# A change to a kernel

A Trainium2 kernel in Tile. Each change is traced through the code before it is run; then its result is given, and at the end why.

## The inputs

The reference program's inputs, by name, type and shape:

~~~text
L0_attn_hidden_states: float32 [4, 256, 512]
L0_attn_Wq: float32 [4096, 512]
L0_attn_Wk: float32 [1024, 512]
L0_attn_Wv: float32 [1024, 512]
L0_attn_Wo: float32 [512, 4096]
L0_attn_Wg: float32 [4096, 512]
L0_attn_Win: float32 [32, 512]
L0_attn_dt_bias: float32 [32]
L0_attn_A_log_bias: float32 [32]
L0_attn_gnorm_w: float32 [128]
L0_ffn_router_weight: float32 [64, 512]
L0_ffn_router_bias: float32 [64]
L0_ffn_expert_bias: float32 [64, 512]
L1_attn_in_proj_w: float32 [18560, 512]
L1_attn_conv_w: float32 [10240, 1, 4]
L1_attn_conv_b: float32 [10240]
L1_attn_dt_bias: float32 [128]
L1_attn_A_log: float32 [128]
L1_attn_D: float32 [128]
L1_attn_norm_w: float32 [8192]
L1_attn_out_proj_w: float32 [512, 8192]
L1_ffn_A: float32 [64, 16, 512]
L1_ffn_B: float32 [64, 512, 16]
L1_ffn_Wr: float32 [64, 512]
~~~

## The kernel

This version passes the check below. Parts that the changes do not touch are left out, as marked.

~~~python
from contextlib import ExitStack
from itertools import islice
import numpy as np
import concourse.bass as bass
import concourse.tile as tile
from concourse import mybir
from concourse.masks import make_identity
from concourse._compat import with_exitstack
F32 = mybir.dt.float32
F32R = mybir.dt.float32r
AF = mybir.ActivationFunctionType
ALU = mybir.AluOpType
AX = mybir.AxisListType
PSUM = bass.MemoryType.PSUM
P = 128
NB, SEQ, HID = 4, 256, 512
NT = NB * SEQ // P
KC = HID // P
HT = NT // 2
FREE = HT * P
EPS = 1e-5
GONE = -30000.0
YB = 3
LONE1, FIRST3, LONE3 = 3, 1, 2
PUMP = 1
AHEAD = 0
BANK1, BANK3 = "o", "x"
LATE = (0, 3)
STEP1 = "K S0 W T S1 S2 W G0 G1 K C K P U A0 K W P A1 T P P Q0 N0 W W N1 Q1 T T W K D F".split()
SIDE1 = "S0 W G0 T P K C W W P P W S1 K G1 S2 U P A0 N0 A1 P Q0 T W T F W N1 K Q1 T T D W W".split()
STEP3 = "W T0 M0 B I0 W I1 T1 O0 G0 W W O1 W M1 W P O2 W W G1 P W O3 D0 D1 W W".split()
SIDE3 = "T0 I0 I1 M0 P B P P O0 W O1 G0 T1 G1 W W P M1 O2 O3 W P W P D0 D1 E E".split()
def mid(ap, n):
    return ap.unsqueeze(1).to_broadcast([ap.shape[0], n, ap.shape[1]])
def last(ap, n):
    return ap.unsqueeze(2).to_broadcast([ap.shape[0], ap.shape[1], n])
class Ctx:
    pass
def constants(k, tc, pool):
    nc = tc.nc
    k.ident = pool.tile([P, P], F32, name="ident")
    make_identity(nc, k.ident)
    k.upper = pool.tile([P, P], F32, name="upper")
    nc.gpsimd.memset(k.upper, 1.0)
    nc.gpsimd.affine_select(
        out=k.upper, in_=k.upper, compare_op=ALU.is_ge, fill=0.0, base=0,
        pattern=[[1, P]], channel_multiplier=-1,
    )
    k.lower = pool.tile([P, P], F32, name="lower")
    nc.gpsimd.memset(k.lower, 1.0)
    nc.gpsimd.affine_select(
        out=k.lower, in_=k.lower, compare_op=ALU.is_gt, fill=0.0, base=0,
        pattern=[[-1, P]], channel_multiplier=1,
    )
    k.ones = pool.tile([P, 1], F32, name="ones")
    nc.gpsimd.memset(k.ones, 1.0)
    k.mean = pool.tile([P, P], F32R, name="mean")
    nc.vector.tensor_scalar(k.mean, k.ident, 0.0, 1.0 / P, ALU.mult, ALU.add)
    k.eps = pool.tile([P, 1], F32, name="eps")
    nc.gpsimd.memset(k.eps, EPS)
    k.neghalf = pool.tile([P, 4], F32, name="neghalf")
    nc.gpsimd.memset(k.neghalf, -0.5)
def moments(k, tc, t, tag):
    nc = tc.nc
    stats = k.small([P, 6], f"stats_{tag}_{t}", "ln_stats")
    nc.vector.bn_stats(stats, k.x[t])
    mv = k.small([P, 2], f"mv_{tag}_{t}", "ln_mv", 6)
    nc.vector.bn_aggr(mv, stats)
    rstd = k.small([P, 1], f"rstd_{tag}_{t}", "ln_rstd", 6)
    nc.gpsimd.tensor_scalar_add(rstd, mv[:, 1:2], EPS)
    nc.gpsimd.tensor_tensor(rstd, rstd, k.neghalf[:, 0:1], ALU.pow)
    return mv[:, 0:1], rstd
def centre(k, tc, t, of, tag, into="xn"):
    bufs = 1 if into == "xn" else 2
    xn = k.wk.tile([P, HID], F32, tag=into, name=f"xn_{tag}_{t}", bufs=bufs)
    tc.nc.vector.tensor_scalar(xn, k.x[t], *of, ALU.subtract, ALU.mult)
    return xn
def turned(k, tc, xn, name):
    ps = k.psum.tile([P, KC, P], F32, tag=k.bank, name=f"ps_{name}")
    for c in range(KC):
        tc.nc.tensor.transpose(ps[:, c, :], xn[:, c * P:(c + 1) * P], k.ident)
    return ps
def normalize(k, tc, half, tag, into=("xn",)):
# ... lines 84 to 88 left out
    yield
    for at, t in enumerate(tiles):
        xn = xns[at]
        ps = turned(k, tc, xn, f"xn_{tag}_{t}")
        hi, lo = (part[:, :, at * P:at * P + P] for part in k.xs[half])
        nc.scalar.copy(hi, ps)
        nc.vector.tensor_tensor(lo, ps, hi.bitcast(F32), ALU.subtract)
        if at + ahead < HT:
            xns.append(centre(k, tc, tiles[at + ahead], of[at + ahead], tag, into[at % ahead]))
        yield
def split(k, tc, w, name, tag, scale=None, late=False):
    nc = tc.nc
    n = w.shape[1]
    bufs = 3 if tag == "w" else 2
    hi = k.wp.tile([P, 2, HID], F32R, tag=tag + "h", name=f"{name}_h", bufs=bufs)[:, 0:n, :]
    lo = k.wp.tile([P, 2, HID], F32R, tag=tag + "l", name=f"{name}_l", bufs=bufs)[:, 0:n, :]
    if scale is None:
        high = nc.scalar.copy(hi, w)
        if late:
            tc.keep_in_program_order(high)
        nc.gpsimd.tensor_tensor(lo, w, hi.bitcast(F32), ALU.subtract)
    else:
        for i in range(n):
            high = nc.scalar.activation(hi[:, i, :], w[:, i, :], AF.Copy, scale=scale[i])
            nc.vector.scalar_tensor_tensor(
                lo[:, i, :], w[:, i, :], scale[i], hi[:, i, :].bitcast(F32),
                ALU.mult, ALU.subtract,
            )
            if late:
                tc.keep_in_program_order(high)
    return hi, lo
class Weights:
    def __init__(self, k, tc):
        self.k, self.tc = k, tc
        self.all, self.at, self.due = [], 0, -1
    def add(self, src, name, tag, scale=None):
        n = len(self.all)
        one = Ctx()
        one.src, one.name, one.tag, one.scale, one.raw = src, name, tag, scale, None
        self.all.append(one)
        def parts():
            self.until(n)
            return one.parts
        parts.n = n
        return parts
    def load(self, n):
        if n < len(self.all) and self.all[n].raw is None:
            one = self.all[n]
            one.raw = self.k.wp.tile([P, 2, HID], F32, tag="raw", name=f"raw_{one.name}")
            self.tc.nc.sync.dma_start(one.raw, one.src)
    def until(self, n):
        while self.at <= n:
            one = self.all[self.at]
            self.load(self.at)
            one.parts = split(self.k, self.tc, one.raw, one.name, one.tag, one.scale, self.at in LATE)
            one.raw = one
            self.at += 1
            self.load(self.at)
            self.load(self.at + 1)
    def step(self):
        if self.at <= self.due:
            self.until(self.at)
def chunk(w, n):
    return [part[:, n, :].rearrange("p (c m) -> p c m", c=KC) for part in w]
def proj(k, tc, w, half, name, tag="x"):
    bufs = 1 if tag in "ty" else 2
    ps = k.psum.tile([P, FREE], F32, tag=tag, name=f"ps_{name}", bufs=bufs)
    x = k.xs[half]
    terms = [(w[0], x[0]), (w[0], x[1]), (w[1], x[0])]
    for c in range(KC):
        for n, (a, b) in enumerate(terms):
            tc.nc.tensor.matmul(
                ps, a[:, c, :], b[:, c, :], start=(c == 0 and n == 0), stop=(c == KC - 1 and n == 2)
            )
    return ps
def steps_of(k, tc, half, w, n, bias, amp, top, dt, start, cum, tag, spare, weigh=False, into="xn"):
    nc = tc.nc
    ps = proj(k, tc, w, half, f"dt{tag}_{half}", k.bank)
    room = k.wk.tile([P, FREE], F32, tag=into, name=f"room{tag}_{half}", bufs=1 if into == "xn" else 2)
    vT = room[0:n, :]
    nc.vector.tensor_scalar_add(vT, ps[0:n, :], bias)
    yield
    ps = k.psum.tile([P, HT, n], F32, tag=k.bank, name=f"ps_v{tag}_{half}")
# ... lines 172 to 175 left out
    spare = k.wk.tile([P, FREE], F32, tag=spare, name=f"e{tag}_{half}", bufs=4)
# ... lines 177 to 182 left out
    k.act(e, e, AF.Exp, scale=-1.0)
# ... lines 184 to 195 left out
    al = spare[:, 0:HT * n].rearrange("p (t h) -> p t h", t=HT)
    nc.vector.tensor_tensor(al, dt.rearrange("p b z h -> p (b z) h"), mid(amp, HT), ALU.mult)
    yield
    ps = k.psum.tile([n, HT, P], F32, tag=k.bank, name=f"ps_cum{tag}_{half}")
    for t in range(HT):
        nc.tensor.matmul(ps[:, t, :], al[:, t, :], k.upper, start=True, stop=True)
    cumT = room[0:n, :]
    nc.scalar.copy(cumT, ps.rearrange("h t l -> h (t l)"))
    for z in range(2):
        nc.sync.dma_start(
            cum[z].rearrange("h (b l) -> h b l", b=2),
            cumT.rearrange("h (b z l) -> h z b l", b=2, z=2)[:, z],
        )
    ps = k.psum.tile([P, 2, 2, n], F32, tag=k.bank, name=f"ps_in{tag}_{half}")
    nc.tensor.matmul(
        ps.rearrange("p b z h -> p (b z h)"), k.upper, spare[:, 0:HT * n],
        start=True, stop=True,
    )
    within = start[:, 0:2].rearrange("p z h b -> p b z h")
# ... lines 215 to 217 left out
    ps = k.psum.tile([P, 2, n], F32, tag=k.bank, name=f"ps_tail{tag}_{half}")
    nc.tensor.matmul(ps, k.lower, al[:, 0::2, :], start=True, stop=True)
    if weigh:
        nc.vector.tensor_scalar_max(e, dt, 1.2e-38)
        k.act(e, e, AF.Ln)
        nc.vector.tensor_tensor(across, ps, e[:, :, 0, :], ALU.add)
        nc.vector.tensor_tensor(within, within, e, ALU.add)
    else:
        nc.vector.tensor_copy(across, ps)
    yield
def exponents(k, tc, cum, start, name):
    nc = tc.nc
    gb = k.wk.tile([P, 2, 4, P], F32, tag="gb", name=f"gb_{name}")
    nc.sync.dma_start(
        gb.rearrange("p z q l -> p z (q l)"),
        cum.rearrange("z h f -> z (h f)").partition_broadcast(P),
    )
    m = k.wk.tile([P, 3, 4, P], F32, tag="m", name=f"m_{name}")
    for blk, engine in enumerate((nc.vector, nc.gpsimd, nc.gpsimd)):
        at = start[:, blk].rearrange("p h b -> p (h b)")
        engine.tensor_tensor(m[:, blk], gb[:, min(blk, 1)], last(at, P), ALU.add)
    causal = m[:, 0:2].rearrange("p z q l -> p (z q) l")
    nc.gpsimd.affine_select(
        out=causal, in_=causal, compare_op=ALU.is_ge, fill=GONE, base=0,
        pattern=[[0, 8], [1, P]], channel_multiplier=-1,
    )
    k.act(m, m, AF.Exp)
    return m
def retention(k, tc, io, arrive, begun, done, tail):
    nc = tc.nc
    NH, NG = 32, 8
    with ExitStack() as st:
        only = st.enter_context(tc.tile_pool(name="s1", bufs=2))
        dram = st.enter_context(tc.tile_pool(name="s1d", bufs=1, space=bass.MemoryType.DRAM))
# ... lines 252 to 254 left out
        at = 2 * SEQ
        start = room[:, at:at + 3 * n].rearrange("p (a k h b) -> p a k h b", a=2, k=3, h=NH)
        qs = k.wk.tile([P, 2, 2, FREE], F32R, tag="big", name="qs")
        cum = [dram.tile([2, NH, FREE // 2], F32, name=f"cum1_{half}") for half in range(2)]
        arrive(0)
        bias = k.small([NH, 1], "dtb1")
        nc.sync.dma_start(bias, io["L0_attn_dt_bias"])
        amp = k.small([P, NH], "amp1")
        nc.sync.dma_start(amp, io["L0_attn_A_log_bias"].partition_broadcast(P))
        win = k.wk.tile([P, KC, P], F32, tag="yh", name="win", bufs=YB)
        nc.gpsimd.memset(win, 0.0)
        nc.sync.dma_start(win[:, :, 0:NH], io["L0_attn_Win"])
        k.act(amp, amp, AF.Exp)
        nc.vector.tensor_scalar_mul(amp, amp, -1.0)
        wd = [k.wk.tile([P, KC, P], F32R, tag="yl", name=f"win_{part}", bufs=YB) for part in "hl"]
        nc.scalar.copy(wd[0], win)
        nc.vector.tensor_tensor(wd[1], win, wd[0].bitcast(F32), ALU.subtract)
        def steps(half):
            dt = k.small([P, 2, 2, NH], f"dt1_{half}", "lg", 1)
            yield from steps_of(
                k, tc, half, wd, NH, bias, amp, None, dt, start[:, half], cum[half], "1", "y", True,
                "gb",
            )
        def rope(ps, hi, lo, name):
            ps = ps.rearrange("p (b s) -> p b s", b=2)
            t1 = k.wk.tile([P, 2, SEQ], F32, tag="cv", name=f"r1_{name}")
            one = nc.vector.tensor_tensor(t1, ps, mid(cos, 2), ALU.mult)
            if name == "k_0_0":
                tc.keep_in_program_order(one)
            t2 = k.wk.tile([P, 2, SEQ], F32, tag="xd", name=f"r2_{name}")
            nc.vector.tensor_tensor(t2[0:64], ps[64:128], mid(sin[64:128], 2), ALU.mult)
            nc.vector.tensor_tensor(t2[64:128], ps[0:64], mid(sin[0:64], 2), ALU.mult)
            nc.gpsimd.tensor_tensor(t1, t1, t2, ALU.add)
            t1 = t1.rearrange("p b s -> p (b s)")
            nc.scalar.copy(hi, t1)
            nc.vector.tensor_tensor(lo, t1, hi.bitcast(F32), ALU.subtract)
        def keys(g, half, w):
            nm = f"{g}_{half}"
            kk = [k.wk.tile([P, FREE], F32R, tag="a", name=f"k{part}_{nm}", bufs=4) for part in "hl"]
            rope(proj(k, tc, chunk(w, 0), half, f"k_{nm}"), *kk, f"k_{nm}")
            yield
            vT = k.wk.tile([P, FREE], F32, tag="sq", name=f"vT_{nm}", bufs=1)
            nc.scalar.copy(vT, proj(k, tc, chunk(w, 1), half, f"v_{nm}"))
            ps = k.psum.tile([P, HT, P], F32, tag="x", name=f"ps_vt_{nm}")
            for t in range(HT):
                nc.tensor.transpose(ps[:, t, :], vT[:, t * P:t * P + P], k.ident)
            v = [
                k.wk.tile([P, HT, P], F32R, tag="sg", name=f"v{part}_{nm}", bufs=4)
                for part in "hl"
            ]
            nc.scalar.copy(v[0], ps)
            nc.vector.tensor_tensor(v[1], ps, v[0].bitcast(F32), ALU.subtract)
            kv[half] = kk, v
            yield
        def decays(u):
            hs = slice(u.h0, u.h0 + 2)
            u.m = exponents(k, tc, cum[u.half][:, hs, :], start[:, u.half, :, hs], f"1_{u.name}")
        def queries(u, w, h):
            nm = f"q_{u.name}_{h}"
            rope(proj(k, tc, chunk(w, h), u.half, nm), qs[:, 0, h, :], qs[:, 1, h, :], nm)
        def gates(u, w, h, bank="x"):
            nc.scalar.copy(
                u.sg[:, h, :], proj(k, tc, chunk(w, h), u.half, f"g1_{u.name}_{h}", bank)
            )
        def scores(u, blk, tag):
            kh, kl = u.kk
            zj, zi = ((0, 0), (1, 1), (0, 1))[blk]
            ps = k.psum.tile([P, 4, P], F32, tag=tag, name=f"ps_sc_{u.name}_{blk}", bufs=1)
            for b in range(2):
                aj = slice((2 * b + zj) * P, (2 * b + zj) * P + P)
                ai = slice((2 * b + zi) * P, (2 * b + zi) * P + P)
                for i, (a, q) in enumerate(((kh, 0), (kh, 1), (kl, 0))):
                    nc.tensor.matmul(
                        ps[:, b::2, :], a[:, aj], qs[:, q, :, ai], start=(i == 0), stop=(i == 2)
                    )
            m = u.m[:, blk]
            nc.vector.tensor_tensor(m, m, ps, ALU.mult)
            hi = k.wk.tile([P, 4, P], F32R, tag="yh", name=f"mh_{u.name}_{blk}", bufs=YB)
            lo = k.wk.tile([P, 4, P], F32R, tag="yl", name=f"ml_{u.name}_{blk}", bufs=YB)
            nc.scalar.copy(hi, m)
            nc.vector.tensor_tensor(lo, m, hi.bitcast(F32), ALU.subtract)
            u.parts[blk] = hi, lo
        def attend(u, z):
            vh, vl = u.v
            blocks = (((0, 0),), ((0, 2), (1, 1)))[z]
            nm = f"{u.name}_{z}"
            ps = k.psum.tile([P, 4, P], F32, tag="g", name=f"ps_y1_{nm}")
            for b in range(2):
                terms = []
                for zj, blk in blocks:
                    mh, ml = u.parts[blk]
                    t = 2 * b + zj
                    terms += [(vh, mh, t), (vh, ml, t), (vl, mh, t)]
                for i, (a, m, t) in enumerate(terms):
                    nc.tensor.matmul(
                        ps[:, b::2, :], a[:, t, :], m[:, b::2, :],
# ... lines 351 to 353 left out
        def square(u, z):
            nm = f"{u.name}_{z}"
            ps = u.ps_y[z]
            sq = only.tile([P, 4, P], F32, tag="sq", name=f"sq1_{nm}", bufs=1)
            sh, sl = u.sq[z] = [
                k.wk.tile([P, 4, P], F32R, tag="sqs", name=f"s{part}1_{nm}") for part in "hl"
            ]
            nc.scalar.activation(sq, ps, AF.Square)
            nc.scalar.activation(sh, ps, AF.Square)
            nc.vector.tensor_tensor(sl, sq, sh.bitcast(F32), ALU.subtract)
            sg = u.sg.rearrange("p h (b z l) -> p z (h b) l", b=2, z=2)[:, z]
            nc.vector.tensor_tensor(sg, sg, ps, ALU.mult)
        def norm(u, z, tag):
            nm = f"{u.name}_{z}"
            sh, sl = u.sq[z]
            ps_m = k.psum.tile([P, 4, P], F32, tag=tag, name=f"ps_m1_{nm}", bufs=1)
            nc.tensor.matmul(ps_m, k.mean, sh, start=True, stop=False)
            nc.tensor.matmul(ps_m, k.mean, sl, start=False, stop=True)
            r = only.tile([P, 4, P], F32, tag="rms", name=f"rms1_{nm}")
            k.act(r, ps_m, AF.Ln, bias=k.eps)
            k.act(r, r, AF.Exp, scale=-0.5)
            sg = u.sg.rearrange("p h (b z l) -> p z (h b) l", b=2, z=2)[:, z]
            nc.vector.tensor_tensor(r, r, sg, ALU.mult)
            hi = k.wk.tile([P, 4, P], F32R, tag="y", name=f"yh1_{nm}", bufs=4)
            lo = k.wk.tile([P, 4, P], F32R, tag="y", name=f"yl1_{nm}", bufs=4)
            nc.scalar.copy(hi, r)
            nc.vector.tensor_tensor(lo, r, hi.bitcast(F32), ALU.subtract)
            u.y[z] = hi, lo
        def finish(u, z):
            wh, wl = u.w.o()
            yh, yl = u.y[z]
            for b in range(2):
                t = HT * u.half + 2 * b + z
                ps = k.psum.tile([P, HID], F32, tag="o", name=f"ps_o1_{u.name}_{z}{b}")
                i = 0
                for h in range(2):
                    for y, w in ((yh, wh), (yh, wl), (yl, wh)):
                        nc.tensor.matmul(
                            ps, y[:, 2 * h + b, :], w[:, h, :], start=(i == 0), stop=(i == 5)
# ... lines 393 to 397 left out
        for gs in [[g] for g in range(NG - LONE1)] + [range(NG - LONE1, NG)]:
            unit = [(g, hp, half) for g in gs for hp in range(2) for half in range(2)]
            if len(gs) > 1 or gs[0] == NG - 1:
                unit.sort(key=lambda one: one[2])
            for g, hp, half in unit:
                u = Ctx()
                u.g, u.hp, u.half, u.h0, u.name = g, hp, half, 4 * g + 2 * hp, f"{g}_{hp}_{half}"
                u.parts, u.ps_y, u.sq, u.y, u.r = {}, {}, {}, {}, {}
                units.append(u)
        before = None
        gnorm = k.small([P, 1], "gnorm")
        add = k.weights.add
        for u in units:
            if before is not None and (before.g, before.hp) == (u.g, u.hp):
                u.w = before.w
            else:
                u.w = w = Ctx()
                if u.hp == 0:
                    w.kv = add(io["L0_kv"][u.g], f"wkv_{u.name}", "w")
                w.q = add(io["L0_attn_Wq"][u.g, u.hp], f"wq_{u.name}", "w")
                w.g = add(io["L0_attn_Wg"][u.g, u.hp], f"wg_{u.name}", "w")
                w.o = add(io["L0_attn_Wo"][u.g, u.hp], f"wo1_{u.name}", "wo", (gnorm, gnorm))
            before = u
        k.weights.load(0)
        nc.sync.dma_start(cos, io["cos"])
        nc.sync.dma_start(sin, io["sin"])
        nc.sync.dma_start(gnorm, io["L0_attn_gnorm_w"])
        k.weights.load(1)
        for i in range(-1, len(units) + 1):
            before, u, after = (
                units[j] if 0 <= j < len(units) else None for j in (i - 1, i, i + 1)
            )
            first = after is not None and all(one.half != after.half for one in units[0:i + 1])
            new = iter(())
            k.bank = "x"
            if i < 0:
                for _ in normalize(k, tc, 0, "1", ("cv", "xd")):
                    pass
                k.weights.until(0)
# ... lines 437 to 439 left out
                k.weights.until(after.w.g.n)
            if after is not None and after.hp == 0:
                new = keys(after.g, after.half, after.w.kv())
            if first:
# ... lines 444 to 453 left out
            def ready():
                for _ in new:
                    pass
                after.kk, after.v = kv[after.half]
                decays(after)
            def close():
                finish(before, 1)
                if all(one.half != before.half for one in units[i:]):
                    done(before.half)
            def gate(u, h):
                if h == 0:
                    u.sg = only.tile([P, 2, FREE], F32, tag="sg", name=f"sg1_{u.name}", bufs=1)
                gates(u, u.w.g(), h, "x" if i >= 0 else "g")
            def silu():
                k.act(u.sg, u.sg, AF.Silu)
            def value(z):
                attend(u, z)
                square(u, z)
            k.bank = BANK1
            step = dict(
                S=lambda z: scores(u, z, "tyt"[z]), G=lambda h: i and gate(u, h), U=silu, A=value,
                N=lambda z: norm(u, z, "yt"[z]), F=lambda: finish(u, 0), C=close,
                Q=lambda h: queries(after, after.w.q(), h),
                K=lambda: next(new, None), D=ready, P=k.pump, T=lambda: k.pump(1, True),
                W=k.weights.step,
# ... lines 479 to 494 left out
def router(k, tc, io):
    nc = tc.nc
    NE = 64
    wr = k.room[:, 5 * SEQ:6 * SEQ].rearrange("p (c e) -> p c e", c=KC)
    nc.sync.dma_start(wr, io["L0_ffn_router_weight"])
    bias = k.room[:, 5 * SEQ - NE:5 * SEQ]
# ... lines 501 to 503 left out
    def route(half):
# ... lines 505 to 509 left out
        for at in range(HT + 1):
            if at:
                ps = k.psum.tile([P, NE], F32, tag=k.bank, name=f"ps_lg2_{tiles[at - 1]}")
# ... lines 513 to 518 left out
            if at < HT:
                tag, bufs = ("y", 4) if half else ("xd", 2)
                xT = k.wk.tile([P, KC, P], F32, tag=tag, name=f"xT_{tiles[at]}", bufs=bufs)
# ... lines 522 to 535 left out
        for at in range(HT):
# ... lines 537 to 541 left out
        ps = k.psum.tile([NE, HT, P], F32, tag=k.bank, name=f"ps_t2_{half}")
        for at in range(HT):
            nc.tensor.transpose(ps[:, at, :], lg[:, at, :], k.ident)
        wT = k.wk.tile([P, HT, P], F32, tag="xd", name=f"wT2_{half}")[0:NE]
        nc.scalar.copy(wT, ps)
        yield
        for at, t in enumerate(tiles):
# ... lines 549 to 552 left out
            ps = k.psum.tile([P, HID], F32, tag=k.bank, name=f"ps_o2_{t}")
# ... lines 554 to 557 left out
def state_space(k, tc, io):
    nc = tc.nc
    NH, NG, D = 128, 8, 64
    NC = 8
    TAPS = 4
    BS, CS = 64, 72
    cw = k.const.tile([P, 80, TAPS], F32, name="cw")
    nc.sync.dma_start(cw, io["L1_attn_conv_w"])
    cb = k.const.tile([P, 80], F32, name="cb")
    nc.sync.dma_start(cb, io["L1_attn_conv_b"])
    skip = k.const.tile([P, 64], F32, name="skip")
    nc.sync.dma_start(skip, io["L1_attn_D"])
    nw = k.const.tile([P, 64], F32, name="nw")
    nc.sync.dma_start(nw, io["L1_attn_norm_w"])
    bias = k.const.tile([NH, 1], F32, name="dtb3")
    nc.sync.dma_start(bias, io["L1_attn_dt_bias"])
    amp = k.const.tile([P, NH], F32, name="amp3")
    nc.sync.dma_start(amp, io["L1_attn_A_log"].partition_broadcast(P))
    dt, start, ready = {}, {}, set()
    cum = [k.dram.tile([2, NH, FREE // 2], F32, name=f"cum3_{half}") for half in range(2)]
    own = Ctx()
    def prepare(half):
# ... lines 580 to 583 left out
        raw = k.wk.tile([P, 1, FREE], F32, tag="xn", name=f"raw_wdt_{half}", bufs=1)
# ... lines 585 to 588 left out
        def room(size, name):
            if half == 0:
                return k.const.tile([P, size], F32, name=f"{name}3_0")
            return own.only.tile([P, size], F32, name=f"{name}3_1")
# ... lines 593 to 598 left out
        )
        ready.add(half)
    def conv(ps, out, ch):
        acc = k.wk.tile([P, 2, SEQ], F32, tag="cv", name=f"conv_{k.n}")
        k.n += 1
        ps = ps.rearrange("p (b s) -> p b s", b=2)
        nc.scalar.activation(acc, ps, AF.Copy, scale=cw[:, ch, TAPS - 1:TAPS])
        for j in range(1, TAPS):
            nc.vector.scalar_tensor_tensor(
                acc[:, :, j:], ps[:, :, :SEQ - j], cw[:, ch, TAPS - 1 - j:TAPS - j],
                acc[:, :, j:], ALU.mult, ALU.add,
            )
        k.act(out, acc.rearrange("p b s -> p (b s)"), AF.Silu, bias=cb[:, ch:ch + 1])
    def group(p):
        g, half = p.g, p.half
        bc = [
            k.wk.tile([P, FREE], F32, tag="y", name=f"bc_{g}_{half}_{n}", bufs=4) for n in range(2)
        ]
        for n, first in enumerate((BS, CS)):
            conv(proj(k, tc, chunk(p.w.bc(), n), half, f"bc_{g}_{half}_{n}"), bc[n], first + g)
        s = own.only.tile([P, 3, 2, P], F32, tag="cb", name=f"cb_{g}_{half}", bufs=2)
        for b in range(2):
            ps = k.psum.tile([P, 3, P], F32, tag="x", name=f"ps_cb_{g}_{half}_{b}")
            for n, (zs, zl) in enumerate(((0, 0), (1, 1), (0, 1))):
                fs, fl = (2 * b + zs) * P, (2 * b + zl) * P
                nc.tensor.matmul(
                    ps[:, n, :], bc[0][:, fs:fs + P], bc[1][:, fl:fl + P],
                    start=True, stop=True,
                )
            nc.scalar.copy(s[:, :, b, :], ps)
        cbs[g, half] = s
    def decays(p, n):
        hs = slice(2 * (p.ch + n), 2 * (p.ch + n) + 2)
        m = p.e.pop(n, None) or exponents(
            k, tc, cum[p.half][:, hs, :], start[p.half][:, :, hs], f"{p.name}_{n}"
        )
        mh = m.rearrange("p z (h b) l -> p z h (b l)", h=2)
        nc.vector.tensor_tensor(
            mh, mh, cbs[p.g, p.half].rearrange("p z b l -> p z (b l)").unsqueeze(2)
            .to_broadcast([P, 3, 2, 2 * P]), ALU.mult,
        )
        p.m.append(m)
    def inputs(p, n):
        xs = k.wk.tile([P, FREE], F32, tag="a", name=f"xs_{p.name}_{n}", bufs=4)
        conv(proj(k, tc, chunk(p.w.x(), n), p.half, f"x_{p.name}_{n}"), xs, p.ch + n)
        p.xs.append(xs)
    def gate(p, n):
        sg = k.wk.tile([P, FREE], F32, tag="sg", name=f"sg_{p.name}_{n}", bufs=4)
        k.act(sg, proj(k, tc, chunk(p.w.g(), n), p.half, f"g_{p.name}_{n}", "g"), AF.Silu)
        p.sg.append(sg)
    def turn(p, n):
        nm, ch, xs = f"{p.name}_{n}", p.ch + n, p.xs[n]
        ps = k.psum.tile([P, HT, P], F32, tag="t", name=f"ps_t_{nm}", bufs=1)
        for t in range(HT):
            nc.tensor.transpose(ps[:, t, :], xs[:, t * P:t * P + P], k.ident)
        xd = k.wk.tile([P, HT, 2, D], F32, tag="xd", name=f"xd_{nm}")
        nc.vector.tensor_tensor(
            xd, ps.rearrange("p t (h d) -> p t h d", h=2),
            dt[p.half][:, :, 2 * ch:2 * ch + 2].unsqueeze(3)
            .to_broadcast([P, HT, 2, D]), ALU.mult,
        )
        p.xd.append(xd)
    def mixer(p, n):
        nm, ch, xs, m, xd = f"{p.name}_{n}", p.ch + n, p.xs[n], p.m[n], p.xd[n]
        ps_y = k.psum.tile([P, HT, P], F32, tag="y", name=f"ps_y_{nm}", bufs=1)
        for b in range(2):
            for z, terms in ((0, ((0, 0),)), (1, ((0, 2), (1, 1)))):
                for i, (zs, blk) in enumerate(terms):
                    for h in range(2):
                        nc.tensor.matmul(
                            ps_y[h * D:h * D + D, 2 * b + z, :],
                            xd[:, 2 * b + zs, h, :], m[:, blk, 2 * h + b, :],
                            start=(i == 0), stop=(i == len(terms) - 1),
                        )
        nc.vector.scalar_tensor_tensor(
            xs, xs, skip[:, ch:ch + 1], ps_y.rearrange("p t l -> p (t l)"),
            ALU.mult, ALU.add,
        )
        nc.gpsimd.tensor_tensor(xs, xs, p.sg[n], ALU.mult)
        yh = k.wk.tile([P, FREE], F32R, tag="yh", name=f"yh_{nm}", bufs=YB)
        yl = k.wk.tile([P, FREE], F32R, tag="yl", name=f"yl_{nm}", bufs=YB)
        nc.scalar.copy(yh, xs)
        nc.vector.tensor_tensor(yl, xs, yh.bitcast(F32), ALU.subtract)
        p.y.append((yh, yl))
        if p.cp == 0 and n == 0:
            sqs[p.g, p.half] = k.wk.tile([P, FREE], F32, tag="sqs", name=f"sqs_{nm}")
            nc.scalar.activation(sqs[p.g, p.half], xs, AF.Square)
        else:
            sq = k.wk.tile([P, FREE], F32, tag="sq", name=f"sq3_{nm}", bufs=1)
            nc.scalar.activation(sq, xs, AF.Square)
            total = sqs[p.g, p.half]
            nc.gpsimd.tensor_tensor(total, total, sq, ALU.add)
    def scale(p):
        ps = k.psum.tile([P, HT], F32, tag="t", name=f"ps_m3_{p.name}", bufs=1)
        for t in range(HT):
            nc.tensor.matmul(
                ps[:, t:t + 1], sqs[p.g, p.half][:, t * P:t * P + P], k.ones,
                start=True, stop=True,
            )
        p.r = k.small([P, HT], f"r3_{p.name}", "r")
        nc.vector.tensor_scalar(p.r, ps, 1.0 / (NC * P), EPS, ALU.mult, ALU.add)
        nc.gpsimd.tensor_tensor(p.r, p.r, k.neghalf, ALU.pow)
    def output(p, t):
        if p.cp == 0 and t == 0:
            acc[p.g, p.half] = k.wk.tile([P, HT, HID], F32, tag="big", name=f"acc_{p.name}")
        if p.cp == NC // 2 - 1 and t == 0:
            scale(p)
        ps = k.psum.tile([P, HID], F32, tag="o", name=f"ps_o3_{p.name}_{t}")
        at = slice(t * P, t * P + P)
        i = 0
        for n in range(2):
            yh, yl = p.y[n]
            wh, wl = p.w.o()
            for y, w in ((yh, wh), (yh, wl), (yl, wh)):
                nc.tensor.matmul(ps, y[:, at], w[:, n, :], start=(i == 0), stop=(i == 5))
                i += 1
        a = acc[p.g, p.half][:, t, :]
        if p.cp == 0:
            nc.scalar.copy(a, ps)
        else:
            nc.vector.tensor_tensor(a, a, ps, ALU.add)
        if p.cp == NC // 2 - 1:
            xt = k.x[HT * p.half + t]
            nc.vector.scalar_tensor_tensor(xt, a, p.r[:, t:t + 1], xt, ALU.mult, ALU.add)
    add = k.weights.add
    cbs, sqs, acc = {}, {}, {}
    pairs = []
    order = [range(FIRST3 * NC // 2)]
    order += [[n] for n in range(order[0].stop, NG * NC // 2 - LONE3)]
    order += [range(NG * NC // 2 - LONE3, NG * NC // 2)]
    for together in order:
        pair = [(*divmod(n, NC // 2), half) for half in range(2) for n in together]
        for g, cp, half in pair:
            p = Ctx()
            p.g, p.cp, p.half, p.ch, p.name = g, cp, half, NC * g + 2 * cp, f"{g}_{cp}_{half}"
            p.e, p.m, p.xs, p.sg, p.xd, p.y = {}, [], [], [], [], []
            if pairs and (pairs[-1].g, pairs[-1].cp) == (g, cp):
                p.w = pairs[-1].w
            else:
                p.w = w = Ctx()
                if cp == 0:
                    w.bc = add(io["L1_attn_in_bc"][g], f"wbc_{p.name}", "w")
                w.x = add(io["L1_attn_in_x"][g, cp], f"wx_{p.name}", "w")
                w.g = add(io["L1_attn_in_gate"][g, cp], f"wg_{p.name}", "w")
                w.o = add(
                    io["L1_attn_out_proj_w"][g, cp], f"wo_{p.name}", "wo",
                    (nw[:, p.ch:p.ch + 1], nw[:, p.ch + 1:p.ch + 2]),
                )
            pairs.append(p)
    def run(done):
        with tc.tile_pool(name="s3", bufs=1, reuse_waits="tile") as own.only:
            for i in range(-1, len(pairs) + 1):
                k.bank = BANK3
                before, p, after = (
                    pairs[j] if 0 <= j < len(pairs) else None for j in (i - 1, i, i + 1)
                )
                if i + 2 < len(pairs):
                    k.weights.due = pairs[i + 2].w.g.n
                else:
                    k.weights.due = len(k.weights.all) - 1
                if after is not None and after.half not in ready:
                    k.pump(1000, True)
                def shared():
                    if after.cp == 0:
                        group(after)
                def put(t):
                    output(before, t)
                    if t == HT - 1 and all(one.half != before.half for one in pairs[i:]):
                        done(before.half)
                step = dict(
                    B=shared, I=lambda n: inputs(after, n), G=lambda n: gate(after, n),
                    D=lambda n: decays(after, n), T=lambda n: turn(p, n), M=lambda n: mixer(p, n),
                    O=put, W=k.weights.step, P=k.pump, E=lambda: k.pump(1, True),
                )
                for one in SIDE3 if k.side else STEP3:
                    who = {"T": p, "M": p, "O": before, "P": k, "E": k, "W": k}.get(one[0], after)
                    if who is not None and (i >= 0 or not AHEAD or one[0] not in "IG"):
                        step[one[0]](*(int(n) for n in one[1:]))
    def ahead(i):
        p = pairs[0]
        assert 0 in ready
        n = i % 2
        if i < 2:
            inputs(p, n)
        elif i < 4:
            gate(p, n)
        else:
            hs = slice(2 * (p.ch + n), 2 * (p.ch + n) + 2)
            p.e[n] = exponents(k, tc, cum[0][:, hs, :], start[0][:, :, hs], f"{p.name}_{n}")
    return ahead, prepare, run
def adapters(k, tc, io, out):
    nc = tc.nc
    NE, R = 64, 16
    NC = NE * R // P
    GONE = -3.0e38
    gates = [k.dram.tile([NE, FREE], F32, name=f"gates_{half}") for half in range(2)]
    own = Ctx()
    own.raw = []
    own.wa = [
        k.weights.add(io["L1_ffn_A"][:, c:c + 2, :], f"wa_{c}", "w" if c < 6 else "wo")
        for c in range(0, NC, 2)
    ]
    def prepare(half):
        if half == 0:
            parts = k.wk.tile([P, 2, KC, P], F32R, tag="big", name="wr4_parts")
            own.wr = parts[:, 0], parts[:, 1]
            wr = k.wk.tile([P, KC, P], F32, tag="xd", name="wr4")
            nc.gpsimd.memset(wr, 0.0)
            nc.sync.dma_start(wr[:, :, 0:NE], io["L1_ffn_Wr"])
            nc.scalar.copy(own.wr[0], wr)
            nc.gpsimd.tensor_tensor(own.wr[1], wr, own.wr[0].bitcast(F32), ALU.subtract)
            yield
        yield from normalize(k, tc, half, "4", ("xn", "cv", "cv"))
        chunks = iter(range(NC if half == 0 else 0))
        ps = proj(k, tc, own.wr, half, f"lg4_{half}", k.bank)
        lgT = k.wk.tile([P, FREE], F32, tag="xd", name=f"lgT_{half}")[0:NE, :]
        nc.scalar.copy(lgT, ps[0:NE, :])
        yield True
        ps = k.psum.tile([P, HT, NE], F32, tag=k.bank, name=f"ps_lgt4_{half}")
        for at in range(HT):
# ... lines 819 to 823 left out
        for at in range(HT):
# ... lines 825 to 840 left out
        ps = k.psum.tile([NE, HT, P], F32, tag=k.bank, name=f"ps_t4_{half}")
        for at in range(HT):
            nc.tensor.transpose(ps[:, at, :], lg[:, at, :], k.ident)
        gT = k.wk.tile([P, FREE], F32, tag="xd", name=f"gT_{half}")[0:NE, :]
# ... lines 845 to 850 left out
    def first(c):
        ps = proj(k, tc, chunk(own.wa[c // 2](), c % 2), 0, f"h4_0_{c}", "g")
        tag = "a" if c < 2 else "sg" if c < 4 else "y"
        own.raw.append(k.wk.tile([P, FREE], F32, tag=tag, name=f"raw4_{c}", bufs=4))
        nc.scalar.copy(own.raw[c], ps)
    def second():
        wide = k.wk.tile([P, 3, FREE], F32R, tag="m", name="wb_2h"), k.wk.tile([P, 3, FREE], F32R, tag="m", name="wb_2l")
        third = [part[:, 0:2, :] for part in wide]
        fourth = [
            k.wk.tile([P, 2, HID], F32R, tag="gb", name=f"wb_3{part}") for part in "hl"
        ]
        both = [k.wk.tile([P, 2, 2, HID], F32R, tag="big", name=f"wb_{n}") for n in range(2)]
        own.wb = [third, fourth] + [(part[:, 0], part[:, 1]) for part in both]
        for c, (hi, lo) in enumerate(own.wb):
            raw = k.wp.tile([P, 2, HID], F32, tag="raw", name=f"raw_wb_{c}")
# ... lines 866 to 868 left out
    def run():
        def room(tag, name):
            bufs = dict(a=4, sg=4, y=4, yh=YB, yl=YB)[tag]
            return k.wk.tile([P, FREE], F32R, tag=tag, name=name, bufs=bufs)
        while len(k.side) > 1:
            k.pump(1, True)
        second()
        def hidden(half):
            hid = []
            for c in range(NC):
                tag = ("cv", "sqs")[c % 2]
                gate = k.wk.tile([P, FREE], F32, tag=tag, name=f"gate_{half}_{c}")
                nc.sync.dma_start(
                    gate, gates[half][8 * c:8 * c + 8, :].unsqueeze(1).to_broadcast([8, R, FREE])
                )
                if half == 0:
                    ps = own.raw[c]
                else:
                    ps = proj(
                        k, tc, chunk(own.wa[c // 2](), c % 2), half, f"h4_{half}_{c}", "gtgy"[c % 4]
                    )
                nc.vector.tensor_tensor(gate, gate, ps, ALU.mult)
                tags = ("yh", "yl") if c < 3 else ("y", "y") if c == 7 else (("a", "a"), ("sg", "sg"))[(c + 1) % 2]
                hi, lo = (
                    room(tag, f"hid_{half}_{c}_{part}") for tag, part in zip(tags, "hl")
                )
                nc.scalar.copy(hi, gate)
                nc.vector.tensor_tensor(lo, gate, hi.bitcast(F32), ALU.subtract)
                hid.append((hi, lo))
            return hid
        for half in range(2):
            hid = hidden(half)
            if half == 0:
                k.pump(1000, True)
            for at in range(HT):
                t = HT * half + at
                cols = slice(at * P, at * P + P)
                ps = k.psum.tile([P, HID], F32, tag="o", name=f"ps_o4_{t}")
                i = 0
                for c in range(NC):
                    for h, w in ((0, 0), (0, 1), (1, 0)):
                        nc.tensor.matmul(
                            ps, hid[c][h][:, cols], own.wb[c // 2][w][:, c % 2, :],
                            start=(i == 0), stop=(i == 3 * NC - 1),
                        )
                        i += 1
                nc.vector.tensor_add(k.x[t], k.x[t], ps)
                nc.sync.dma_start(out[t * P:(t + 1) * P, :], k.x[t])
    return prepare, run
@with_exitstack
def tile_two_layers(ctx: ExitStack, tc: tile.TileContext, io: dict, out: bass.AP):
# ... lines 920 to 922 left out
    def behind(ins):
        for before in k.tables[0]:
            tc.add_manual_dep(
                ins.ins, before.ins.name,
                mybir.DependencyInfo(
                    mybir.DependencyClass.NoSync, mybir.DependencyReason.DATA
                ),
                reason="few table loads",
            )
        k.tables[1].append(ins)
    def act(out, in_, func, bias=0.0, scale=1.0):
        table = "silu_and_others" if func == AF.Silu else "natural_log_exp_and_others"
        if table != k.table:
            k.tables, k.table = (k.tables[1], []), table
            load = nc.scalar.preload_act_table_set(table)
            behind(load)
            k.tables = [load], []
        behind(nc.scalar.activation(out, in_, func, bias=bias, scale=scale))
    def small(shape, name, tag=None, bufs=None):
        pool = k.const if tag is None else k.smalls
        return pool.tile(shape, F32, name=name, **({} if tag is None else {"tag": tag, "bufs": bufs}))
    k.side, k.needs = [], None
    def pump(steps=1, table=False):
        while k.side and steps and (table or not k.needs):
            k.needs = next(k.side[0], k)
            if k.needs is k:
                k.side.pop(0)
                k.needs = None
            else:
                steps -= 1
    k.act, k.small, k.pump = act, small, pump
    k.n = 0
    k.const = ctx.enter_context(tc.tile_pool(name="const", bufs=1))
    k.smalls = ctx.enter_context(tc.tile_pool(name="smalls", bufs=3))
    k.dram = ctx.enter_context(tc.tile_pool(name="dram", bufs=1, space=bass.MemoryType.DRAM))
    k.psum = ctx.enter_context(tc.tile_pool(name="psum", bufs=2, space=PSUM))
    k.x = [k.const.tile([P, HID], F32, name=f"x_{t}") for t in range(NT)]
    def arrive(half):
        for t in range(HT * half, HT * half + HT):
            nc.sync.dma_start(k.x[t], io["L0_attn_hidden_states"][t * P:(t + 1) * P, :])
    k.xs = [
        [k.const.tile([P, KC, 2 * SEQ], F32R, name=f"xs_{h}_{part}") for part in ("hi", "lo")]
# ... lines 965 to 967 left out
    k.wp = ctx.enter_context(tc.tile_pool(name="weights", bufs=2))
    k.weights = Weights(k, tc)
    with tc.tile_pool(name="work", bufs=2) as k.wk:
        k.room = k.wk.tile([P, 8 * SEQ], F32, tag="big", name="room")
        of = Ctx()
        def begun():
            of.route = router(k, tc, io)
            of.ahead3, of.prepare3, of.run3 = state_space(k, tc, io)
            of.prepare4, of.run4 = adapters(k, tc, io, out)
        def done1(half):
            k.side += [of.route(half), of.prepare3(half)]
        def done3(half):
            k.side.append(of.prepare4(half))
# ... lines 981 to 984 left out
    def kxm(w):
        m = w.shape[0]
        return w.reshape(m, KC, P).transpose(2, 1, 0)
    def chunks(w):
        return w.reshape(-1, P, KC, P).transpose(0, 3, 2, 1).reshape(-1, P, HID)
    def paired(w):
        return w.reshape(8, -1, 2, P, HID).transpose(0, 1, 3, 2, 4)
    def both(a, b):
        return np.stack([a, b], axis=2)
# ... lines 994 to 1027 left out
def kernel(**inputs):
# ... lines 1029 to 1031 left out
    arrays, io = {}, {}
    for name, a in layouts({n: np.asarray(v) for n, v in inputs.items()}).items():
        arrays[f"in_{name}_dram"] = a
        io[name] = nc.dram_tensor(
            f"in_{name}_dram", a.shape, mybir.dt.from_np(a.dtype), kind="ExternalInput"
        ).ap()
    out = nc.dram_tensor("out_0_dram", (NB * SEQ, HID), F32, kind="ExternalOutput").ap()
# ... lines 1039 to 1043 left out
~~~

## The check

Each version is built for the chip and then run in the instruction-level simulator with its race detector on. The run must end, and the outputs must be finite and agree with the reference within bounds. A version can fail by a data race, a semaphore race, a deadlock, NaN or inf, wrong values, a read of memory that it has not written, or a refusal by the build. The simulator fills memory that was never written with NaN and refuses most reads of bytes that still belong to an earlier tile. Tile gives a tile its slot at its first write; tiles of one tag take their slots in the order in which the code first writes them, while other ready work may be reordered; a deadlock over slots is found when the kernel is built. The race detector takes semaphore waits and drains, with what follows from them, as order. Queue order serves between TensorE's matmuls and transposes, except in the row-tile case below; on another engine it does not order a compute instruction's write after an earlier compute instruction's read, whatever the distance. It also counts as data races, when nothing orders them, two engines on one PSUM bank and 32-partition quadrant, reads included; two matmuls from different row tiles of one tiling mode into one bank and quadrant; and two Pool instructions in which different Q7 cores both read or both write the same 16 partitions, the cores being counted from each operand's start partition. A wait on an engine's compute instruction covers its earlier compute instructions. Most reads of SBUF or PSUM bytes last written under another tensor's name are refused, padding included.

## Change 1, to the kernel above

~~~diff
--- before.py
+++ after.py
@@ -19,7 +19,7 @@
 HT = NT // 2
 FREE = HT * P
 EPS = 1e-5
-GONE = -30000.0
+NEVER = -3.0e38
 YB = 3
 LONE1, FIRST3, LONE3 = 3, 1, 2
 PUMP = 1
@@ -96,35 +96,25 @@
         if at + ahead < HT:
             xns.append(centre(k, tc, tiles[at + ahead], of[at + ahead], tag, into[at % ahead]))
         yield
-def split(k, tc, w, name, tag, scale=None, late=False):
+def split(k, tc, w, name, tag, late=False):
     nc = tc.nc
     n = w.shape[1]
     bufs = 3 if tag == "w" else 2
     hi = k.wp.tile([P, 2, HID], F32R, tag=tag + "h", name=f"{name}_h", bufs=bufs)[:, 0:n, :]
     lo = k.wp.tile([P, 2, HID], F32R, tag=tag + "l", name=f"{name}_l", bufs=bufs)[:, 0:n, :]
-    if scale is None:
-        high = nc.scalar.copy(hi, w)
-        if late:
-            tc.keep_in_program_order(high)
-        nc.gpsimd.tensor_tensor(lo, w, hi.bitcast(F32), ALU.subtract)
-    else:
-        for i in range(n):
-            high = nc.scalar.activation(hi[:, i, :], w[:, i, :], AF.Copy, scale=scale[i])
-            nc.vector.scalar_tensor_tensor(
-                lo[:, i, :], w[:, i, :], scale[i], hi[:, i, :].bitcast(F32),
-                ALU.mult, ALU.subtract,
-            )
-            if late:
-                tc.keep_in_program_order(high)
+    high = nc.scalar.copy(hi, w)
+    if late:
+        tc.keep_in_program_order(high)
+    nc.gpsimd.tensor_tensor(lo, w, hi.bitcast(F32), ALU.subtract)
     return hi, lo
 class Weights:
     def __init__(self, k, tc):
         self.k, self.tc = k, tc
         self.all, self.at, self.due = [], 0, -1
-    def add(self, src, name, tag, scale=None):
+    def add(self, src, name, tag):
         n = len(self.all)
         one = Ctx()
-        one.src, one.name, one.tag, one.scale, one.raw = src, name, tag, scale, None
+        one.src, one.name, one.tag, one.raw = src, name, tag, None
         self.all.append(one)
         def parts():
             self.until(n)
@@ -140,7 +130,7 @@
         while self.at <= n:
             one = self.all[self.at]
             self.load(self.at)
-            one.parts = split(self.k, self.tc, one.raw, one.name, one.tag, one.scale, self.at in LATE)
+            one.parts = split(self.k, self.tc, one.raw, one.name, one.tag, self.at in LATE)
             one.raw = one
             self.at += 1
             self.load(self.at)
@@ -233,15 +223,17 @@
         cum.rearrange("z h f -> z (h f)").partition_broadcast(P),
     )
     m = k.wk.tile([P, 3, 4, P], F32, tag="m", name=f"m_{name}")
-    for blk, engine in enumerate((nc.vector, nc.gpsimd, nc.gpsimd)):
-        at = start[:, blk].rearrange("p h b -> p (h b)")
-        engine.tensor_tensor(m[:, blk], gb[:, min(blk, 1)], last(at, P), ALU.add)
-    causal = m[:, 0:2].rearrange("p z q l -> p (z q) l")
     nc.gpsimd.affine_select(
-        out=causal, in_=causal, compare_op=ALU.is_ge, fill=GONE, base=0,
-        pattern=[[0, 8], [1, P]], channel_multiplier=-1,
+        out=m[:, 0:2].rearrange("p z q l -> p (z q) l"), in_=gb.rearrange("p z q l -> p (z q) l"),
+        compare_op=ALU.is_ge, fill=NEVER, base=0, pattern=[[0, 8], [1, P]], channel_multiplier=-1,
     )
-    k.act(m, m, AF.Exp)
+    for blk in range(3):
+        for q in range(4):
+            to = m[:, blk, q, :]
+            k.act(
+                to, to if blk < 2 else gb[:, 1, q, :], AF.Exp,
+                bias=start[:, blk, q // 2, q % 2:q % 2 + 1],
+            )
     return m
 def retention(k, tc, io, arrive, begun, done, tail):
     nc = tc.nc
@@ -373,7 +365,7 @@
             k.act(r, ps_m, AF.Ln, bias=k.eps)
             k.act(r, r, AF.Exp, scale=-0.5)
             sg = u.sg.rearrange("p h (b z l) -> p z (h b) l", b=2, z=2)[:, z]
-            nc.vector.tensor_tensor(r, r, sg, ALU.mult)
+            nc.vector.scalar_tensor_tensor(r, r, gnorm, sg, ALU.mult, ALU.mult)
             hi = k.wk.tile([P, 4, P], F32R, tag="y", name=f"yh1_{nm}", bufs=4)
             lo = k.wk.tile([P, 4, P], F32R, tag="y", name=f"yl1_{nm}", bufs=4)
             nc.scalar.copy(hi, r)
@@ -416,7 +408,7 @@
                     w.kv = add(io["L0_kv"][u.g], f"wkv_{u.name}", "w")
                 w.q = add(io["L0_attn_Wq"][u.g, u.hp], f"wq_{u.name}", "w")
                 w.g = add(io["L0_attn_Wg"][u.g, u.hp], f"wg_{u.name}", "w")
-                w.o = add(io["L0_attn_Wo"][u.g, u.hp], f"wo1_{u.name}", "wo", (gnorm, gnorm))
+                w.o = add(io["L0_attn_Wo"][u.g, u.hp], f"wo1_{u.name}", "wo")
             before = u
         k.weights.load(0)
         nc.sync.dma_start(cos, io["cos"])
@@ -677,8 +669,9 @@
         nc.gpsimd.tensor_tensor(xs, xs, p.sg[n], ALU.mult)
         yh = k.wk.tile([P, FREE], F32R, tag="yh", name=f"yh_{nm}", bufs=YB)
         yl = k.wk.tile([P, FREE], F32R, tag="yl", name=f"yl_{nm}", bufs=YB)
-        nc.scalar.copy(yh, xs)
-        nc.vector.tensor_tensor(yl, xs, yh.bitcast(F32), ALU.subtract)
+        w = nw[:, ch:ch + 1]
+        nc.scalar.activation(yh, xs, AF.Copy, scale=w)
+        nc.vector.scalar_tensor_tensor(yl, xs, w, yh.bitcast(F32), ALU.mult, ALU.subtract)
         p.y.append((yh, yl))
         if p.cp == 0 and n == 0:
             sqs[p.g, p.half] = k.wk.tile([P, FREE], F32, tag="sqs", name=f"sqs_{nm}")
@@ -740,10 +733,7 @@
                     w.bc = add(io["L1_attn_in_bc"][g], f"wbc_{p.name}", "w")
                 w.x = add(io["L1_attn_in_x"][g, cp], f"wx_{p.name}", "w")
                 w.g = add(io["L1_attn_in_gate"][g, cp], f"wg_{p.name}", "w")
-                w.o = add(
-                    io["L1_attn_out_proj_w"][g, cp], f"wo_{p.name}", "wo",
-                    (nw[:, p.ch:p.ch + 1], nw[:, p.ch + 1:p.ch + 2]),
-                )
+                w.o = add(io["L1_attn_out_proj_w"][g, cp], f"wo_{p.name}", "wo")
             pairs.append(p)
     def run(done):
         with tc.tile_pool(name="s3", bufs=1, reuse_waits="tile") as own.only:
~~~

### Trace

1. The hunks in order.
- `GONE = -30000.0` becomes `NEVER = -3.0e38`.
- `split` loses `scale`; every weight takes the ScalarE copy and the Pool subtract. Tags "wh", "wl", "woh", "wol" keep their bufs.
- `Weights.add` and `until` drop `scale`.
- `exponents`: the three adds go; `affine_select` reads `gb` and writes `m[:, 0:2]`; twelve `Exp` activations with a pointer bias from `start` replace one. Tags "gb" and "m".
- `norm`: the product becomes `scalar_tensor_tensor(r, r, gnorm, sg, mult, mult)`.
- Layer 1 `w.o` loses `(gnorm, gnorm)`.
- `mixer`: `yh`, `yl` are scaled by `nw[:, ch:ch + 1]`.
- Layer 3 `w.o` loses its two `nw` columns.

2. Is `GONE` still read? Its printed module-level use was `fill=GONE`, now `fill=NEVER`. `adapters` defines its own `GONE`. Parts of `router` and `steps_of` are left out and cannot be checked. `split` is called in the printed code only from `until`, with `late` now sixth on both sides.

3. Shapes of the select. `gb` is `[P, 2, 4, P]`, so `p (z q) l` gives `[128, 8, 128]`; `m[:, 0:2]` gives the same, matching `pattern=[[0, 8], [1, P]]`. The old add read `gb[:, min(blk, 1)]`: block 0 from z=0, block 1 from z=1, block 2 from z=1. The new select maps z=0 and z=1 to blocks 0 and 1, and block 2 reads `gb[:, 1, q, :]`. Both operands are SBUF from partition 0, legal on Pool. The DMA writes all of `gb` before the read.

4. Coverage of `m`. Blocks 0 and 1 are written whole by the select, kept or filled. Block 2 is written by the activations q=0..3, which read `gb`, not `m`. No byte of `m` is read before it is written under its name.

5. Bias index. The old operand was `start[:, blk]` flattened as `(h b)` with h=2, b=2, so q = 2h + b. For q=0,1,2,3 the new index `[q // 2, q % 2]` gives (0,0), (0,1), (1,0), (1,1), which agrees. The argument is `start[:, u.half, :, hs]`, of shape `[P, 3, 2, 2]`, so the bias is one fp32 element per partition in SBUF. Layer 3 passes `start[p.half][:, :, hs]`, which the old rearrange also took as `p h b`. The Trainium skill, "ScalarE: Activation LUTs", allows a `[128,1]` pointer bias, applied as a fused multiply-add before the lookup.

6. Can the mask give NaN or inf? A masked element computes exp(-3.0e38 + start). The fp32 limit is about 3.4e38 and `start` is a cumulated decay plus ln(dt), no lower than about -87 for the logarithm given the clamp `1.2e-38`. The sum stays finite and the exponential is 0. Kept elements compute exp(gb + start), the same fp32 sum as before. The later product with scores or `cbs` is 0 times a finite number.

7. Slots of "gb". The last readers are now ScalarE activations of block 2, traced inside `exponents` itself. The next "gb" tile with 2 bufs waits on instructions earlier in program order. Table order through `behind` adds edges only to earlier instructions: activations of one table follow the load, and the next load follows all twelve. All edges point backwards, so no cycle arises from them. Allocation order per tag is unchanged, "m" being first written by Pool instead of VectorE.

8. Pool neighbours. The check counts two Pool instructions, with nothing ordering them, in which different Q7 cores both read or both write the same 16 partitions. The new select starts both operands at partition 0 over 128 partitions, so core k serves 16k to 16k+15 on each. The new Pool subtract for "wo" weights reads `raw` and `hi` and writes `lo`, all `[128, 2, 512]` from partition 0. The removed Pool adds carried waits on the `gb` DMA and on `start`; the select now waits on the DMA and each activation on the writer of `start`, by tracked tile dependencies.

9. Layer 1 arithmetic. In `finish`, `matmul(ps, y[:, 2 * h + b, :], w[:, h, :])` contracts over partitions of both `y` and `w`. The old scale multiplied partition p of `w` by `gnorm[p]` for both h. The new code multiplies partition p of `r` by `gnorm[p]` before the split into `hi`, `lo`. The contraction is equal. `gnorm` is assigned in the body of `retention` before the unit loop, so the closure resolves, and its DMA `dma_start(gnorm, ...)` is traced before the first `norm`. Operands `r`, `gnorm`, `sg` are fp32 SBUF from partition 0, so the start-partition rule in the Trainium skill, "VectorE: DVE Perf Modes", is met. Is the shape of `sg` legal? The view `(h b)` merges strides 512 and 256 into one dim of 4 with step 256, leaving two free dims, `[4, 128]`. `conv` issues the same instruction with two free dims and a pointer scalar.

10. Layer 3 arithmetic. The old scale for `w[:, n, :]` was `nw[:, p.ch + n]`. In `mixer`, `ch = p.ch + n`, and `output` pairs `p.y[n]` with `w[:, n, :]`. First pair: ch 0 and 1; g=3, cp=2: ch 28 and 29; last: g=7, cp=3: ch 62 and 63, inside the 64 columns. The squares still read the unscaled `xs`, so `scale` is unaffected. `yl = xs*w - yh` repeats the instruction pair removed from `split`, with an F32R output, Copy and a pointer scale. `nw` is loaded once into `k.const` at the top of `state_space`.

11. What goes with the removed branch? `LATE = (0, 3)`: weight 3 is the first `w.o` (kv 0, q 1, g 2, o 3). Its two activations were kept in program order; now its single copy is, by `if late`. The wait on the `gnorm` DMA moves from `split` to `norm`. The `raw` slot is now released by a Pool read traced in the same call, and the allocation point of `lo` for "wol" has not moved.

12. Space. No tile is added or enlarged, and PSUM tags are untouched.

13. Weighing. No certain fault appears. The riskiest new access is the block 2 activation, which reads `gb[:, 1, q, :]` and is the first writer of `m[:, 2]`; it is closed by `for q in range(4)` covering the block and by the full DMA into `gb`. Next is the fill of -3.0e38, closed by the finite sum in step 6. What remains is a possible use of `GONE` in unprinted lines and a schedule change on ScalarE that might expose a slot deadlock, neither shown by printed lines. The version is expected to pass.

Verdict before the run: it passes the check (chance of passing: 80 in 100).

### Result

The version passed the check. It also gave the right result on a Trainium2 chip.

## Why change 1 passed

A near version produced NaN or inf:

~~~text
NonfiniteError: dt.float32@gb_0_0_0_0_9037_set:[[1024, 128], [1, 128]]_acted has 1856 nonfinite elements, 11.328125%
~~~

From that version to this one (the hunks that bear on the fault; 3 others are left out):

~~~diff
--- before.py
+++ after.py
@@ -223,16 +223,16 @@
         cum.rearrange("z h f -> z (h f)").partition_broadcast(P),
     )
-    m = k.wk.tile([P, 3, 4, P] if causal else [P, 2, 3, 2, P], F32, tag="m", name=f"m_{name}")
-    if causal:
-        nc.gpsimd.affine_select(
-            out=m[:, 0:2].rearrange("p z q l -> p (z q) l"), in_=gb.rearrange("p z q l -> p (z q) l"),
-            compare_op=ALU.is_ge, fill=NEVER, base=0, pattern=[[0, 8], [1, P]], channel_multiplier=-1,
-        )
+    m = k.wk.tile([P, 3, 4, P], F32, tag="m", name=f"m_{name}")
+    nc.gpsimd.affine_select(
+        out=m[:, 0:2].rearrange("p z q l -> p (z q) l"), in_=gb.rearrange("p z q l -> p (z q) l"),
+        compare_op=ALU.is_ge, fill=NEVER, base=0, pattern=[[0, 8], [1, P]], channel_multiplier=-1,
+    )
     for blk in range(3):
         for q in range(4):
-            h, b = divmod(q, 2)
-            to = m[:, blk, q, :] if causal else m[:, h, blk, b, :]
-            src = to if causal and blk < 2 else gb[:, min(blk, 1), q, :]
-            k.act(to, src, AF.Exp, bias=start[:, blk, h, b:b + 1])
+            to = m[:, blk, q, :]
+            k.act(
+                to, to if blk < 2 else gb[:, 1, q, :], AF.Exp,
+                bias=start[:, blk, q // 2, q % 2:q % 2 + 1],
+            )
     return m
 def retention(k, tc, io, arrive, begun, done, tail):
@@ -619,19 +619,14 @@
                 )
             nc.scalar.copy(s[:, :, b, :], ps)
-        causal = s[:, 0:2].rearrange("p z b l -> p (z b) l")
-        nc.gpsimd.affine_select(
-            out=causal, in_=causal, compare_op=ALU.is_ge, fill=0.0, base=0,
-            pattern=[[0, 4], [1, P]], channel_multiplier=-1,
-        )
         cbs[g, half] = s
     def decays(p, n):
         hs = slice(2 * (p.ch + n), 2 * (p.ch + n) + 2)
         m = p.e.pop(n, None) or exponents(
-            k, tc, cum[p.half][:, hs, :], start[p.half][:, :, hs], f"{p.name}_{n}", False
+            k, tc, cum[p.half][:, hs, :], start[p.half][:, :, hs], f"{p.name}_{n}"
         )
-        mh = m.rearrange("p h z b l -> p h (z b l)")
-        nc.vector.scalar_tensor_tensor(
-            mh, mh, 1.0, mid(cbs[p.g, p.half].rearrange("p z b l -> p (z b l)"), 2),
-            ALU.min, ALU.mult,
+        mh = m.rearrange("p z (h b) l -> p z h (b l)", h=2)
+        nc.vector.tensor_tensor(
+            mh, mh, cbs[p.g, p.half].rearrange("p z b l -> p z (b l)").unsqueeze(2)
+            .to_broadcast([P, 3, 2, 2 * P]), ALU.mult,
         )
         p.m.append(m)
@@ -780,5 +775,5 @@
         else:
             hs = slice(2 * (p.ch + n), 2 * (p.ch + n) + 2)
-            p.e[n] = exponents(k, tc, cum[0][:, hs, :], start[0][:, :, hs], f"{p.name}_{n}", False)
+            p.e[n] = exponents(k, tc, cum[0][:, hs, :], start[0][:, :, hs], f"{p.name}_{n}")
     return ahead, prepare, run
 def adapters(k, tc, io, out):
~~~

The place most likely to break was `exponents`, where the add of `start` moved into the bias of `Exp` and the mask, already ahead of `Exp`, moved ahead of that add too. It holds because `affine_select(... in_=gb ..., fill=NEVER ...)` writes `m[:, 0:2]` first, and blocks 0 and 1 then read `to`, the masked copy. A masked element computes exp(-3.0e38 + start), a finite sum that gives 0. Block 2 reads `gb[:, 1, q, :]` unmasked, as the earlier kernel did.

The rule, from the code and the message: where the argument at masked positions can exceed the fp32 range of `Exp`, the mask, or a clamp of that argument, must come before the exponential. At the positions the mask removes, the difference of cumulated decays has the opposite sign and can exceed the fp32 range of `Exp`.

The near version put the select under `if causal:` and called `exponents(..., False)` for the state-space layer. `src` was then raw `gb` for every block, and the clamp `1.0 ... ALU.min` and the product with the masked `s` came only afterwards. The message names an activation result of a `gb` tile, `gb_0_0_0_0_9037_set ... _acted`, with 1856 of 128 × 128 = 16384 elements nonfinite, 11.328125%. The name is the state-space layer's: its calls pass `f"{p.name}_{n}"`, which gives `0_0_0_0`, while layer 1 passes `f"1_{u.name}"`, so its tiles begin with `gb_1_`. The blocks with masked positions are 0 and 1; the message does not say in words which of them it was. Whether the later `min` would have rescued the result on a chip: not run.

The trace in hindsight. Step 6 decided it: the fill precedes `Exp`, the sum -3.0e38 + start stays finite, and masked elements become 0. Steps 3 to 5 closed the block and bias mapping, steps 9 and 10 the moved scales.



Step 2 rested on left-out lines for other uses of `GONE`; step 5 inferred the layer 3 shape of `start` from the old rearrange; step 6 took the meaning of `start` from partly left-out `steps_of`, and its bound of -87 covers only the logarithm, which `steps_of` adds only under `if weigh:`. The pass settles both open doubts: no `GONE` lookup failed, and the build found no slot deadlock. The chip run confirms the values.

To carry over. When a causal mask or the add of an offset is moved around an `Exp` of cumulated decays, check that every block with masked positions reads the masked copy, and that fill plus bias stays finite in fp32. A clamp or a zero mask applied after the exponential leaves inf in the activation's own output.
